# Cross-attention with layer norms and a capacity-limited top-2 mixture of experts

A Trainium2 kernel in raw Bass, and a series of changes to it. Each change is traced through the code, then its result is given.

The first phase walks 16 batches with `over_batches` as a software pipeline: one `step` handles the queries of batch i + 1, the row maxima and first scores of batch i, the rest of the softmax of batch i - 1, and the normalisation, routing and scatter of older batches. Pool scatters routed rows into `slots` by indirect DMA. The second phase takes eight experts in pairs with `over_experts`; each expert's ten slot tiles are split into `CHUNKS`, pass through gate, up and down products, and are scattered into `back[k]`. The tensor engine fills PSUM banks, the scalar engine does exponentials, Silu and copies, the vector engine does reductions, multiplies and weighting, and many buffers are doubled by parity. Counting semaphores alone order the engines, and each wait names the count that must have been reached.

## The inputs

The reference program's inputs, by name, type and shape:

~~~text
x: float32 [16, 256, 128]
ctx_1024: float32 [16, 64, 128]
mask_BxS2_ik0: int32 [16, 64]
L0_xattn_Wq: float32 [128, 128]
L0_xattn_Wk: float32 [128, 128]
L0_xattn_Wv: float32 [128, 128]
L0_xattn_Wo: float32 [128, 128]
L0_ffn_gate_w: float32 [8, 128]
L0_ffn_wi_gate: float32 [8, 512, 128]
L0_ffn_wi_up: float32 [8, 512, 128]
L0_ffn_wo: float32 [8, 128, 512]
~~~

## The kernel

This version passes the check below. Parts that the changes do not touch are left out, as marked.

~~~python
from contextlib import ExitStack
import concourse.bass as bass
import numpy as np
from concourse import mybir
F32 = mybir.dt.float32
F32R = mybir.dt.float32r
BF16 = mybir.dt.bfloat16
I32 = mybir.dt.int32
ALU = mybir.AluOpType
ACT = mybir.ActivationFunctionType
AX = mybir.AxisListType
P = 128
B, LQ, LK, D = 16, 256, 64, 128
HEADS, DPH = 16, 8
GROUPS, HG = 4, 4
TOKENS = B * LQ
TILES = TOKENS // P
E, F, TOPK = 8, 512, 2
CAP = int(TOKENS / E * 1.25)
ESLOTS = TOPK * CAP
SLOTS = E * ESLOTS
STILES = ESLOTS // P
ROW = 132
EPS = 1e-5
BIG = float(2.0 ** 127)
SCALE = DPH ** -0.5
ONE_ROW = 96
NROW = ONE_ROW + 1 + HEADS
FT = F // P
CHUNKS = [(0, 4), (4, 4), (8, 2)]
C_IDENT = 0
C_KMASK = C_IDENT + P
C_VMASK = C_KMASK + GROUPS * HG
C_REV = C_VMASK + 2 * P
C_BASE = C_REV + E
C_TRASH = C_BASE + TOPK * E
C_TOKEN = C_TRASH + TILES * TOPK
C_TRI = C_TOKEN + TILES
NCONST = C_TRI + P
# ... lines 40 to 64 left out
def program(nc, x, ctx, mask, wq, wk, wv, wo, gate, wgu, wdn, const, empty, zeros, out):
    slots = nc.dram_tensor("slots", [SLOTS + TOPK * TOKENS, ROW], F32, kind="Internal").ap()
    back = [nc.dram_tensor(f"back{k}", [TOKENS + ESLOTS, D], F32, kind="Internal").ap() for k in range(TOPK)]
    x_t = x.rearrange("(t p) d -> p t d", p=P)
    out_t = out.rearrange("(t p) d -> p t d", p=P)
    with ExitStack() as stack:
        def sb(name, shape, dt=F32, where=stack):
            return where.enter_context(nc.sbuf_tensor(name, shape, dt))
        def sem(name):
            return stack.enter_context(nc.semaphore(name))
        X = sb("X", [P, TILES, D])
        C = sb("C", [P, NCONST])
        W_RAW = [sb(f"w_raw{v}", [P, 2 * F + FT * D]) for v in range(2)]
        W_HI = [sb(f"w_hi{v}", [P, 2 * F], F32R) for v in range(2)]
        W_LO = [sb(f"w_lo{v}", [P, 2 * F], F32R) for v in range(2)]
        XL = [sb(f"xl{v}", [P, STILES, ROW]) for v in range(2)]
        IDX = [sb(f"idx{v}", [P, STILES], I32) for v in range(2)]
        part1 = ExitStack()
        def s1(name, shape, dt=F32):
            return sb(name, shape, dt, part1)
        TRI = s1("tri", [P, P], BF16)
        ONES = s1("ones", [P, P], BF16)
        CTX = s1("ctx", [P, B, 2, LK])
        CTXM = s1("ctxm", [P, B, LK])
        CTX_HI = s1("ctx_hi", [P, B * LK], F32R)
        CTX_LO = s1("ctx_lo", [P, B * LK], F32R)
        MASKI = s1("maski", [P, B, LK], I32)
        MASKF = s1("maskf", [P, B, LK])
        ANY = s1("any", [P, B])
        NW = D + GROUPS * 96
        WQK = s1("wqk", [P, NW])
        WQK_HI = s1("wqk_hi", [P, NW], F32R)
        WQK_LO = s1("wqk_lo", [P, NW], F32R)
        SEL_HI = s1("sel_hi", [P, GROUPS, 3, 32], F32R)
        SEL_LO = s1("sel_lo", [P, GROUPS, 3, 32], F32R)
        WV = s1("wv", [P, D])
        WO = s1("wo", [P, D])
        GATE = s1("gate", [P, E])
        KC = s1("kc", [P, B, GROUPS, LK])
        VALL = s1("vall", [P, B, D])
        STATS = s1("stats", [P, TILES, 6])
        MV = s1("mv", [P, TILES, 2])
        VE = s1("ve", [P, TILES])
        RSTD = s1("rstd", [P, TILES])
        HALF = s1("half", [P, TILES])
        XN = [s1(f"xn{v}", [P, 2, D]) for v in range(2)]
        XT_HI = [s1(f"xt_hi{v}", [P, LQ], F32R) for v in range(2)]
        XT_LO = [s1(f"xt_lo{v}", [P, LQ], F32R) for v in range(2)]
        Q_HI = s1("q_hi", [P, LQ], F32R)
        Q_LO = s1("q_lo", [P, LQ], F32R)
        QS = [s1(f"qs{v}", [P, GROUPS, LQ], F32R) for v in range(2)]
        KS = [s1(f"ks{v}", [P, GROUPS, HG * LK], F32R) for v in range(2)]
        V2 = [s1(f"v2{v}", [P, 2, GROUPS, 32]) for v in range(2)]
        MNEG = [s1(f"mneg{v}", [P, 2, 1 + HEADS]) for v in range(2)]
        PROBS = [s1(f"probs{v}", [P, GROUPS, 2, LQ]) for v in range(2)]
        LOGD = s1("logd", [P, LQ])
        GUESS = s1("guess", [P, LQ])
        ERR = s1("err", [P, LQ])
        RNEG = s1("rneg", [P, LQ])
        AT = s1("at", [P, LQ])
# ... lines 125 to 128 left out
        RALL = s1("rall", [P, TILES, ROW])
        RN = [s1(f"rn{v}", [P, 2, D]) for v in range(2)]
        X2T = [s1(f"x2t{v}", [P, LQ]) for v in range(2)]
        ROWS = [s1(f"rows{v}", [P, 2, ROW]) for v in range(2)]
        LOGIT = s1("logit", [P, 4, E])
# ... lines 134 to 137 left out
        TOP = s1("top", [P, TOPK, 4])
        CODE = s1("code", [P, TOPK, 4])
        OH = s1("oh", [P, 4, TOPK, E], BF16)
        SEEN = s1("seen", [P, TOPK * E], BF16)
        SEENF = s1("seenf", [P, TOPK * E])
        ADDED = s1("added", [P, TOPK * E])
        DELTA = s1("delta", [P, 4])
        EXPD = s1("expd", [P, 4])
        DEN = s1("den", [P, 4])
        RK = s1("rk", [P, 4, TOPK])
        SB = s1("sb", [P, 4, TOPK])
        OKAY = s1("okay", [P, 4, TOPK])
        SLOTF = s1("slotf", [P, 4, TOPK])
        SLOT = [s1(f"slot{v}", [P, 2 * TOPK], I32) for v in range(2)]
        part1.close()
        part2 = ExitStack()
        def s2(name, shape, dt=F32):
            return sb(name, shape, dt, part2)
        EX_HI = [s2(f"ex_hi{v}", [P, ESLOTS], F32R) for v in range(2)]
        EX_LO = [s2(f"ex_lo{v}", [P, ESLOTS], F32R) for v in range(2)]
        SG = [s2(f"sg{v}", [P, 512]) for v in range(2)]
        H = [s2(f"h{v}", [P, FT, 512]) for v in range(2)]
        YS = [s2(f"ys{v}", [P, 4, D]) for v in range(2)]
        part2.close()
        part3 = ExitStack()
        FB = [[sb(f"fb{k}{q}", [P, 8, D], F32, part3) for q in range(4)] for k in range(TOPK)]
        part3.close()
        BANK = [stack.enter_context(nc.psum_tensor(f"bank{i}", [P, 512], F32)) for i in range(8)]
        MX, ST, QP, DEN_PS, M0, M1 = BANK[0:2], BANK[2:4], BANK[4], BANK[5], BANK[6], BANK[7]
        OUT_PS = ST[1]
        GATE_PS, UP_PS, TB, Y_PS = BANK[0:2], BANK[2:4], BANK[4:6], BANK[6:8]
# ... lines 169 to 191 left out
        rk_used, slot_ready, rows_ready = sem("rk_used"), sem("slot_ready"), sem("rows_ready")
        rows_kept = sem("rows_kept")
        sent = [sem(f"sent{v}") for v in range(2)]
        xl_in = [sem(f"xl_in{v}") for v in range(2)]
        w_hi_ready, w_ready = sem("w_hi_ready"), sem("w_ready")
        tb_full, ex_hi_ready, ex_ready, idx_ready = sem("tb_full"), sem("ex_hi_ready"), sem("ex_ready"), sem("idx_ready")
        gu_full, sg_ready, h_ready, dn_full, y_ready = sem("gu_full"), sem("sg_ready"), sem("h_ready"), sem("dn_full"), sem("y_ready")
        returned = [sem(f"returned{v}") for v in range(2)]
        fb_in = [sem(f"fb_in{q}") for q in range(4)]
        add_step, out_ready, stored = sem("add_step"), sem("out_ready"), sem("stored")
        IDENT = C[:, C_IDENT:C_IDENT + P]
        KMASK = C[:, C_KMASK:C_VMASK]
        VMASK = C[:, C_VMASK:C_REV].rearrange("p (s g c) -> p s g c", s=2, g=GROUPS)
        def over_batches(eng, step):
            for i in range(-1, 8):
                step(0, i)
            with eng.Fori(4, 7) as it:
                step(it, 0)
                step(it, 1)
            for i in range(14, B + 6):
                step(0, i)
        def has(it, off, ahead):
            return not isinstance(it, int) or 0 <= off + ahead < B
        def wait(eng, s, value):
            if not isinstance(value, int) or value > 0:
                eng.wait_ge(s, value)
        def held(eng, value):
            return value if isinstance(value, int) else eng.to_reg(value)
        def over_experts(eng, pair):
            pair(0, False)
            with eng.Fori(1, E // 2 - 1) as it:
                pair(it, False)
            pair(E // 2 - 1, True)
        RETURNS = [[0, 0], [4, 0], [4, 4], [6, 4], [6, 8], [10, 8], [10, 10]]
        block = stack.enter_context(nc.Block())
        @block.sync
        def _(sp):
            sp.dma_start(C[:], const).then_inc(const_in, 16)
            sp.dma_start(MASKI[:].rearrange("p b k -> p (b k)"),
                         mask.rearrange("b k -> (b k)").rearrange("(a n) -> a n", a=1).to_broadcast([P, B * LK])
                         ).then_inc(mask_in, 16)
            sp.dma_start(CTX[:], ctx).then_inc(ctx_in, 16)
            sp.dma_start(WQK[:, 0:D], wq).then_inc(w_in, 16)
            sp.dma_start(WQK[:, D:], wk).then_inc(w_in, 16)
            sp.dma_start(WV[:], wv).then_inc(w_in, 16)
            sp.dma_start(WO[:], wo).then_inc(w_in, 16)
            sp.dma_start(GATE[:], gate).then_inc(w_in, 16)
            sp.wait_ge(setup, 5)
            sp.wait_ge(pool_setup, 1)
            for g in range(GROUPS):
                sp.dma_start(KC[ONE_ROW:ONE_ROW + 1, :, g, :], MASKF[ONE_ROW:ONE_ROW + 1]).then_inc(ext_in, 16)
            for e in range(E):
                sp.dma_start(slots[e * ESLOTS:(e + 1) * ESLOTS, :], empty).then_inc(filled, 16)
            for k in range(TOPK):
                for q in range(TOKENS // 1024):
                    sp.dma_start(back[k][q * 1024:(q + 1) * 1024, :], zeros).then_inc(filled, 16)
            for v in range(2):
                sp.dma_start(W_RAW[v][:, 0:2 * F], wgu[v]).then_inc(raw_in[v], 16)
                sp.dma_start(W_RAW[v][:, 2 * F:], wdn[v]).then_inc(raw_in[v], 16)
            for v in range(2):
                sp.wait_ge(sent[v], 64 * (B // 2))
            for v in range(2):
                sp.dma_start(XL[v][:], slots[v * ESLOTS:(v + 1) * ESLOTS, :].rearrange("(t p) c -> p t c", p=P)
                             ).then_inc(xl_in[v], 16)
            def pair(it, last):
                for v in range(2):
                    if last:
                        continue
                    sp.wait_ge(y_ready, 6 * it + 3 * v + 3)
                    e = 2 * it + (v + 2)
                    sp.dma_start(W_RAW[v][:, 0:2 * F], wgu[bass.ds(e, 1)].rearrange("a p f -> (a p) f")).then_inc(raw_in[v], 16)
                    sp.dma_start(W_RAW[v][:, 2 * F:], wdn[bass.ds(e, 1)].rearrange("a p f -> (a p) f")).then_inc(raw_in[v], 16)
                    sp.dma_start(XL[v][:], slots[bass.ds(e * ESLOTS, ESLOTS), :].rearrange("(t p) c -> p t c", p=P)
                                 ).then_inc(xl_in[v], 16)
            over_experts(sp, pair)
            for v in range(2):
                sp.wait_ge(returned[v], 16 * 10 * (E // 2))
            for q in range(4):
                for k in range(TOPK):
                    sp.dma_start(FB[k][q][:], back[k][q * 1024:(q + 1) * 1024, :].rearrange("(t p) d -> p t d", p=P)
                                 ).then_inc(fb_in[q], 16)
            for q in range(4):
                sp.wait_ge(out_ready, q + 1)
                sp.dma_start(out_t[:, 8 * q:8 * q + 8, :], X[:, 8 * q:8 * q + 8, :]).then_inc(stored, 16)
            sp.wait_ge(stored, 64)
        @block.gpsimd
        def _(pool):
            nc.gpsimd.memset(KC[ONE_ROW:, :, :, :], 1.0).then_inc(pool_setup, 1)
            pool.wait_ge(pool_setup, 1)
            nc.gpsimd.memset(HALF[:], -0.5).then_inc(pool_setup, 1)
            pool.wait_ge(pool_setup, 2)
            pool.wait_ge(ve_ready, 1)
            nc.gpsimd.tensor_tensor(RSTD[:], VE[:], HALF[:], ALU.pow).then_inc(rstd_ready, 1)
            pool.wait_ge(const_in, 16)
            nc.gpsimd.memset(SEL_HI[:, :, 1, :].bitcast(F32), 0.0)
            nc.gpsimd.memset(SEL_LO[:].bitcast(F32), 0.0).then_inc(pool_setup, 1)
            pool.wait_ge(pool_setup, 3)
            ident_g = IDENT.rearrange("p (g c) -> p g c", g=GROUPS)
            for part, sel in ((0, SEL_HI), (2, SEL_HI), (1, SEL_LO)):
                ins = nc.gpsimd.tensor_copy(sel[:, :, part, :], ident_g)
            ins.then_inc(pool_setup, 1)
            pool.wait_ge(const_in, 16)
            pool.wait_ge(k_used, 8)
            pool.wait_ge(ext_in, 64)
            pool.wait_ge(v_used, 4)
            def spread_keys(it, off, c):
                i = 2 * it + (off + c)
                v = (off + c) % 2
                wait(pool, st_full, 4 * i - 4)
                nc.gpsimd.tensor_tensor(
                    KS[v][0:NROW].rearrange("p g (h k) -> p g h k", h=HG),
                    KC[0:NROW, bass.ds(i, 1)].rearrange("p a g k -> p (a g) k").unsqueeze(2).to_broadcast([NROW, GROUPS, HG, LK]),
                    KMASK[0:NROW].rearrange("p (g h) -> p g h", g=GROUPS).unsqueeze(3).to_broadcast([NROW, GROUPS, HG, LK]),
                    ALU.mult).then_inc(ks_ready, 1)
            def spread_values(it, off):
                i = 2 * it + off
                wait(pool, pv_full, i - 1)
                nc.gpsimd.tensor_tensor(
                    V2[off % 2][:].rearrange("p s g c -> p s (g c)"),
                    VALL[:, bass.ds(i, 1), :].to_broadcast([P, 2, D]),
                    VMASK.rearrange("p s g c -> p s (g c)"), ALU.mult).then_inc(v2_ready, 1)
            def send(it, off, t):
                u = off % 2
                for k in range(TOPK):
                    nc.gpsimd.indirect_dma_start(
                        out=slots[:, :], out_offset=bass.IndirectOffsetOnAxis(ap=SLOT[u][:, TOPK * t + k:TOPK * t + k + 1], axis=0),
                        in_=ROWS[u][:, t, :], in_offset=None).then_inc(sent[u], 16)
            def step(it, off):
                i, u = 2 * it + off, off % 2
                if has(it, off, -2):
                    wait(pool, ve2_ready, i - 1)
                    nc.gpsimd.tensor_tensor(RSTD2[u][:], VE2[u][:], HALF[:, 0:2], ALU.pow).then_inc(rstd2_ready, 1)
                if has(it, off, -6):
                    ready = held(pool, i - 5)
                    pool.wait_ge(filled, 16 * (E + TOPK * TOKENS // 1024))
                    pool.wait_ge(slot_ready, ready)
                    pool.wait_ge(rows_ready, ready)
                    send(it, off, 0)
                if has(it, off, 1):
                    spread_keys(it, off, 1)
                if has(it, off, 0):
                    spread_values(it, off)
                if has(it, off, -6):
                    send(it, off, 1)
            over_batches(pool, step)
            def split_weights(e, v, loads):
                loaded, used = held(pool, 32 * loads), held(pool, 12 * e - 12)
                pool.wait_ge(const_in, 16)
                pool.wait_ge(raw_in[v], loaded)
                wait(pool, gu_full, used)
                nc.gpsimd.tensor_copy(W_HI[v][:], W_RAW[v][:, 0:2 * F]).then_inc(w_hi_ready, 1)
                pool.wait_ge(w_hi_ready, e + 1)
                nc.gpsimd.tensor_tensor(W_LO[v][:], W_RAW[v][:, 0:2 * F], W_HI[v][:].bitcast(F32), ALU.subtract
                                        ).then_inc(w_ready, 1)
            split_weights(0, 0, 1)
            def pair(it, last):
                for v in range(2):
                    if not (last and v == 1):
                        split_weights(2 * it + (v + 1), 1 - v, it + (v + 1))
                    for c, (t0, nt) in enumerate(CHUNKS):
                        n = 3 * v + c
                        rows = held(pool, 6 * it + (n + 1))
                        pool.wait_ge(filled, 16 * (E + TOPK * TOKENS // 1024))
                        pool.wait_ge(y_ready, rows)
                        for t in range(nt):
                            j = t0 + t
                            nc.gpsimd.indirect_dma_start(
                                out=back[j * P // CAP][:, :],
                                out_offset=bass.IndirectOffsetOnAxis(ap=IDX[v][:, j:j + 1], axis=0),
                                in_=YS[n % 2][:, t, :], in_offset=None).then_inc(returned[n % 2], 16)
            over_experts(pool, pair)
            for v in range(2):
                pool.wait_ge(returned[v], 16 * 10 * (E // 2))
        @block.scalar
        def _(act):
            nc.scalar.preload_act_table_set("natural_log_exp_and_others")
            for q in range(4):
                act.dma_start(X[:, 8 * q:8 * q + 8, :], x_t[:, 8 * q:8 * q + 8, :]).then_inc(x_in, 16)
            act.wait_ge(w_in, 80)
            nc.scalar.copy(WQK_HI[:], WQK[:]).then_inc(wsplit, 1)
            act.wait_ge(setup, 3)
            nc.scalar.copy(CTX_HI[:], CTXM[:].rearrange("p b k -> p (b k)")).then_inc(ctx_split, 1)
            for n in range(8):
                g, half = n // 2, n % 2
                act.wait_ge(k_full, n + 1)
                nc.scalar.copy(KC[0:96, 8 * half:8 * half + 8, g, :].bitcast(F32R),
                               MX[n % 2][0:96, :].rearrange("p (b k) -> p b k", k=LK)).then_inc(k_hi, 1)
            for n in range(4):
                act.wait_ge(v_full, n + 1)
                nc.scalar.copy(VALL[:, 4 * n:4 * n + 4, :], ST[n % 2][:].rearrange("p (b d) -> p b d", d=D)).then_inc(v_used, 1)
            def exps(it, off, c, j):
                i = 2 * it + (off + c)
                act.wait_ge(st_full, 4 * i + (j + 1))
                if j == 0:
                    wait(act, pv_full, i - 1)
                nc.scalar.activation(PROBS[(off + c) % 2][:, j].rearrange("p s q -> p (s q)"), ST[j % 2][:], ACT.Exp
                                     ).then_inc(p_ready, 1)
            def stack_queries(it, off, h):
                i, u = 2 * it + off, off % 2
                act.wait_ge(sel_full, 2 * i + (3 + h))
                if h == 0:
                    wait(act, st_full, 4 * i)
                nc.scalar.copy(QS[1 - u][0:96, 2 * h:2 * h + 2, :].rearrange("p g q -> p (g q)"), QP[0:96, :]).then_inc(qs_ready, 1)
            def step(it, off):
                i, u = 2 * it + off, off % 2
                if u == 1 and has(it, off, -5):
                    act.wait_ge(delta_ready, it + ((off - 5) // 2 + 1))
                    nc.scalar.activation(EXPD[:], DELTA[:], ACT.Exp).then_inc(expd_ready, 1)
                if has(it, off, 1):
                    act.wait_ge(tx_full, i + 2)
                    wait(act, q_full, i)
                    nc.scalar.copy(XT_HI[1 - u][:], M0[:, 0:LQ]).then_inc(xth_ready, 1)
                if has(it, off, -1):
                    exps(it, off, -1, 2)
                if has(it, off, -6):
                    act.wait_ge(slot_ready, i - 5)
                    act.wait_ge(rows_kept, i - 5)
                    wait(act, sent[u], 64 * it + 64 * ((off - 6) // 2))
                    nc.scalar.copy(ROWS[u][:], RALL[:, bass.ds(2 * i - 12, 2), :]).then_inc(rows_ready, 1)
                if has(it, off, -1):
                    exps(it, off, -1, 3)
                if has(it, off, 1):
                    act.wait_ge(q_full, i + 2)
                    nc.scalar.mul(Q_HI[:], M0[:, 0:LQ], SCALE).then_inc(qhi_ready, 1)
                if has(it, off, -2):
                    act.wait_ge(tx2_full, i - 1)
                    nc.scalar.copy(X2T[u][:], M1[:, 0:LQ]).then_inc(x2t_ready, 1)
                    nc.scalar.copy(RALL[:, bass.ds(2 * i - 4, 2), 0:D], RN[u][:]).then_inc(rows_kept, 1)
                if has(it, off, -1):
                    act.wait_ge(den_full, i)
                    nc.scalar.activation(LOGD[:], DEN_PS[:, 0:LQ], ACT.Ln).then_inc(logd_ready, 1)
                if has(it, off, 1):
                    stack_queries(it, off, 0)
                if has(it, off, -1):
                    act.wait_ge(logd_ready, i)
                    nc.scalar.activation(GUESS[:], LOGD[:], ACT.Exp, scale=-1.0).then_inc(guess_ready, 1)
                if has(it, off, 0):
                    act.wait_ge(mt_full, i + 1)
                    nc.scalar.copy(QS[u][ONE_ROW:NROW, :, :],
                                   M0[0:1 + HEADS, 0:LQ].unsqueeze(1).to_broadcast([1 + HEADS, GROUPS, LQ])).then_inc(aug_ready, 1)
                if has(it, off, 1):
                    stack_queries(it, off, 1)
                if has(it, off, 0):
                    exps(it, off, 0, 0)
                    exps(it, off, 0, 1)
            over_batches(act, step)
            def slots_hi(tn, v):
                for c, (t0, nt) in enumerate(CHUNKS):
                    act.wait_ge(tb_full, tn + (c + 1))
                    nc.scalar.copy(EX_HI[v][:, t0 * P:(t0 + nt) * P], TB[(3 * v + c) % 2][:, 0:nt * P]).then_inc(ex_hi_ready, 1)
            slots_hi(0, 0)
            def pair(it, last):
                for v in range(2):
                    for c, (t0, nt) in enumerate(CHUNKS):
                        for f in range(FT):
                            m = 12 * v + 4 * c + f
                            act.wait_ge(gu_full, 24 * it + (m + 1))
                            wait(act, h_ready, 24 * it + (m - 1))
                            nc.scalar.activation(SG[m % 2][:, 0:nt * P], GATE_PS[m % 2][:, 0:nt * P], ACT.Silu).then_inc(sg_ready, 1)
                    if not (last and v == 1):
                        slots_hi(6 * it + (3 * v + 3), 1 - v)
            over_experts(act, pair)
        @block.tensor
        def _(pe):
            def product3(ps, hi, lo, m_hi, m_lo):
                nc.tensor.matmul(ps, hi, m_hi, start=True, stop=False)
                nc.tensor.matmul(ps, lo, m_hi, start=False, stop=False)
                return nc.tensor.matmul(ps, hi, m_lo, start=False, stop=True)
# ... lines 460 to 469 left out
            for n in range(4):
                if n >= 2:
                    pe.wait_ge(v_used, n - 1)
                for b in range(4):
                    mm = nc.tensor.matmul(ST[n % 2][:, b * D:(b + 1) * D], CTX[:, 4 * n + b].rearrange("p a k -> p (a k)"), WV[:],
                                          start=True, stop=True)
                mm.then_inc(v_full, 1)
            pe.wait_ge(k_used, 8)
            pe.wait_ge(v_used, 4)
            pe.wait_ge(pool_setup, 4)
            def row_scores(it, off, m):
                i, u = 2 * it + off, off % 2
                t, b = m // 2, m % 2
                if m == 0:
                    pe.wait_ge(qs_ready, 2 * i + 2)
                    pe.wait_ge(ks_ready, i + 1)
                wait(pe, m_ready, 4 * i + (m - 1))
                for gg in range(2):
                    g = 2 * b + gg
                    mm = nc.tensor.matmul(MX[b][:, gg * HG * LK:(gg + 1) * HG * LK],
                                          QS[u][0:ONE_ROW + 1, g, t * P:(t + 1) * P], KS[u][0:ONE_ROW + 1, g, :],
                                          start=True, stop=True)
                mm.then_inc(mx_full, 1)
            def scores(it, off, c, j):
                i, u = 2 * it + (off + c), (off + c) % 2
                if j == 0:
                    pe.wait_ge(aug_ready, i + 1)
                wait(pe, p_ready, 4 * i + (j - 1))
                for s in range(2):
                    mm = nc.tensor.matmul(ST[j % 2][:, s * LQ:(s + 1) * LQ], KS[u][0:NROW, j, s * P:(s + 1) * P],
                                          QS[u][0:NROW, j, :], start=True, stop=True)
                mm.then_inc(st_full, 1)
            def select(it, off, h):
                i = 2 * it + off
                if h == 0:
                    pe.wait_ge(qlo_ready, i + 2)
                wait(pe, qs_ready, 2 * i + (2 + h))
                if h == 0 and off % 2 == 1 and has(it, off, -5):
                    pe.wait_ge(rk_used, it + ((off - 5) // 2 + 1))
                for gg in range(2):
                    g = 2 * h + gg
                    ps = QP[0:96, gg * LQ:(gg + 1) * LQ]
                    nc.tensor.matmul(ps, SEL_HI[:, g].rearrange("p a c -> p (a c)"), Q_HI[:], start=True, stop=False)
                    mm = nc.tensor.matmul(ps, SEL_LO[:, g].rearrange("p a c -> p (a c)"), Q_LO[:], start=False, stop=True)
                mm.then_inc(sel_full, 1)
            def values(it, off, what):
                v = (off + 1) % 2
                for s in range(2):
                    for g in range(GROUPS):
                        w = V2[v][:, s, g, :] if what == 0 else VMASK[:, s, g, :]
                        mm = nc.tensor.matmul((OUT_PS, DEN_PS)[what][32 * g:32 * g + 32, 0:LQ], w,
                                              PROBS[v][:, g, s, :], start=(s == 0), stop=(s == 1))
                return mm
            def step(it, off):
                i, u = 2 * it + off, off % 2
                if has(it, off, -1):
                    scores(it, off, -1, 2)
                if has(it, off, 1):
                    pe.wait_ge(xn_ready, i + 2)
                    wait(pe, qlo_ready, i + 1)
                    for t in range(2):
                        mm = nc.tensor.transpose(M0[:, t * P:(t + 1) * P], XN[1 - u][:, t, :], IDENT)
                    mm.then_inc(tx_full, 1)
                if has(it, off, 0):
                    row_scores(it, off, 0)
                if u == 1 and has(it, off, -5):
                    r = it + (off - 5) // 2
                    pe.wait_ge(oh_ready, r + 1)
                    n = TOPK * E
                    ranks = QP[:, 0:4 * n]
                    oh = OH[:].rearrange("p t k e -> p t (k e)")
                    nc.tensor.matmul(ranks, TRI[:], oh.rearrange("p t n -> p (t n)"), start=True, stop=False, skip_group_check=True)
                    for t in range(3):
                        nc.tensor.matmul(ranks[:, (t + 1) * n:], ONES[:], oh[:, t:t + 1, :].to_broadcast([P, 3 - t, n]),
                                         start=False, stop=False, skip_group_check=True)
                    nc.tensor.matmul(ranks, ONES[:], SEEN[:].unsqueeze(1).to_broadcast([P, 4, n]),
                                     start=False, stop=True, skip_group_check=True).then_inc(rk_full, 1)
                if has(it, off, -1):
                    scores(it, off, -1, 3)
                if has(it, off, 0):
                    row_scores(it, off, 1)
                if has(it, off, 1):
                    pe.wait_ge(xtl_ready, i + 2)
                    product3(M0[:, 0:LQ], WQK_HI[:, 0:D], WQK_LO[:, 0:D], XT_HI[1 - u][:], XT_LO[1 - u][:]).then_inc(q_full, 1)
                if has(it, off, 0):
                    row_scores(it, off, 2)
                if has(it, off, -2):
                    pe.wait_ge(rn_ready, i - 1)
                    pe.wait_ge(x1_ready, i - 1)
                    for t in range(2):
                        mm = nc.tensor.transpose(M1[:, t * P:(t + 1) * P], RN[u][:, t, :], IDENT)
                    mm.then_inc(tx2_full, 1)
                if has(it, off, -1):
                    pe.wait_ge(p_ready, 4 * i)
                    wait(pe, at_ready, i - 1)
                    values(it, off, 1).then_inc(den_full, 1)
                if has(it, off, 0):
                    row_scores(it, off, 3)
                if has(it, off, -2):
                    pe.wait_ge(x2t_ready, i - 1)
                    for t in range(2):
                        mm = nc.tensor.matmul(M1[:, t * E:(t + 1) * E], X2T[u][:, t * P:(t + 1) * P], GATE[:], start=True, stop=True)
                    mm.then_inc(lg_full, 1)
                if has(it, off, 1):
                    select(it, off, 0)
                if has(it, off, -1):
                    pe.wait_ge(v2_ready, i)
                    values(it, off, 0).then_inc(pv_full, 1)
                if has(it, off, 0):
                    pe.wait_ge(m_ready, 4 * i + 4)
                    for t in range(2):
                        mm = nc.tensor.transpose(M0[0:1 + HEADS, t * P:(t + 1) * P], MNEG[u][:, t, :], IDENT)
                    mm.then_inc(mt_full, 1)
                if has(it, off, 1):
                    select(it, off, 1)
                if has(it, off, -1):
                    pe.wait_ge(at_ready, i)
                    if has(it, off, -2):
                        pe.wait_ge(logit_ready, i - 1)
                    for t in range(2):
                        mm = nc.tensor.matmul(M1[:, t * D:(t + 1) * D], AT[:, t * P:(t + 1) * P], WO[:], start=True, stop=True)
                    mm.then_inc(wo_full, 1)
                if has(it, off, 0):
                    scores(it, off, 0, 0)
                    scores(it, off, 0, 1)
            over_batches(pe, step)
            def turn_slots(tn, loads, v):
                pe.wait_ge(xl_in[v], 16 * loads)
                for c, (t0, nt) in enumerate(CHUNKS):
                    wait(pe, ex_ready, tn + (c - 1))
                    for t in range(nt):
                        mm = nc.tensor.transpose(TB[(3 * v + c) % 2][:, t * P:(t + 1) * P], XL[v][:, t0 + t, 0:D], IDENT)
                    mm.then_inc(tb_full, 1)
            def down(it, n, v, nt):
                pe.wait_ge(h_ready, 24 * it + 4 * (n + 1))
                if n >= 2 or not isinstance(it, int):
                    wait(pe, y_ready, 6 * it + (n - 1))
                for t in range(nt):
                    for f in range(FT):
                        mm = nc.tensor.matmul(Y_PS[n % 2][:, t * D:(t + 1) * D], H[n % 2][:, f, t * P:(t + 1) * P],
                                              W_RAW[v][:, 2 * F + f * D:2 * F + (f + 1) * D], start=(f == 0), stop=(f == FT - 1))
                mm.then_inc(dn_full, 1)
            turn_slots(0, 1, 0)
            def pair(it, last):
                for v in range(2):
                    pe.wait_ge(w_ready, 2 * it + (v + 1))
                    for c, (t0, nt) in enumerate(CHUNKS):
                        n = 3 * v + c
                        pe.wait_ge(ex_ready, 6 * it + (n + 1))
                        cols = slice(t0 * P, (t0 + nt) * P)
                        for f in range(FT):
                            m = 4 * n + f
                            wait(pe, h_ready, 24 * it + (m - 1))
                            for ps, w0 in ((GATE_PS, 0), (UP_PS, F)):
                                w = slice(w0 + f * P, w0 + (f + 1) * P)
                                mm = product3(ps[m % 2][:, 0:nt * P], W_HI[v][:, w], W_LO[v][:, w], EX_HI[v][:, cols], EX_LO[v][:, cols])
                            mm.then_inc(gu_full, 1)
                            if f == 1 and c > 0:
                                down(it, n - 1, v, CHUNKS[c - 1][1])
                    if not (last and v == 1):
                        turn_slots(6 * it + (3 * v + 3), it + (v + 1), 1 - v)
                    down(it, 3 * v + 2, v, CHUNKS[2][1])
            over_experts(pe, pair)
        @block.vector
        def _(dve):
# ... lines 635 to 677 left out
            def norm(i, v):
                wait(dve, tx_full, i - 1)
                for t in range(2):
                    tile = 2 * i + t
                    ins = nc.vector.tensor_scalar(
                        XN[v][:, t, :], X[:, bass.ds(tile, 1), :].rearrange("p a d -> p (a d)"),
                        MV[:, bass.ds(tile, 1), 0], RSTD[:, bass.ds(tile, 1)], ALU.subtract, ALU.mult)
                ins.then_inc(xn_ready, 1)
            norm(0, 0)
            ROUTE = 20
            def row_max(it, off, m):
                i, u = 2 * it + off, off % 2
                t, b = m // 2, m % 2
                dve.wait_ge(mx_full, 4 * i + (m + 1))
                if m == 0:
                    wait(dve, mt_full, i - 1)
                nc.vector.tensor_reduce(MNEG[u][:, t, 1 + 8 * b:9 + 8 * b], MX[b][:].rearrange("p (h k) -> p h k", k=LK),
                                        AX.X, ALU.max, negate=True).then_inc(m_ready, 1)
            def link(r, step):
                dve.wait_ge(route_step, ROUTE * r + step)
# ... lines 698 to 771 left out
            def routing(it, off, part):
                if off % 2 == 0 and has(it, off, -4):
                    choose(it + (off - 4) // 2, part)
                elif off % 2 == 1 and has(it, off, -5):
                    place(it + (off - 5) // 2, part)
            def step(it, off):
# ... lines 778 to 843 left out
                if has(it, off, -5):
                    r = it + (off - 5) // 2
                    link(r, ROUTE)
                    wait(dve, sent[1 - u], 64 * r)
                    t = 1 - u
                    spare = C[:, bass.ds(8 * r + (C_TRASH + 4 * t), 2 * TOPK)].rearrange("p (t k) -> p t k", k=TOPK)
                    nc.vector.tensor_tensor(SLOT[t][:].rearrange("p (t k) -> p t k", k=TOPK), SLOTF[:, 2 * t:2 * t + 2, :], spare,
                                            ALU.add).then_inc(slot_ready, 1)
                if has(it, off, -1):
                    dve.wait_ge(wo_full, i)
                    xv = X[:, bass.ds(2 * i - 2, 2), :]
                    nc.vector.tensor_tensor(xv, M1[:, 0:2 * D].rearrange("p (t d) -> p t d", t=2), xv, ALU.add).then_inc(x1_ready, 1)
                    there = held(dve, i)
                    dve.wait_ge(x_in, 64)
                    dve.wait_ge(x1_ready, there)
                    for t in range(2):
                        ins = nc.vector.bn_stats(STATS2[1 - u][:, t, :], X[:, bass.ds(2 * i + (t - 2), 1), :].rearrange("p a d -> p (a d)"))
                    ins.then_inc(ln2_step, 1)
            over_batches(dve, step)
            def slots_lo(tn, v):
                for c, (t0, nt) in enumerate(CHUNKS):
                    cols = slice(t0 * P, (t0 + nt) * P)
                    dve.wait_ge(ex_hi_ready, tn + (c + 1))
                    nc.vector.tensor_tensor(EX_LO[v][:, cols], TB[(3 * v + c) % 2][:, 0:nt * P], EX_HI[v][:, cols].bitcast(F32),
                                            ALU.subtract).then_inc(ex_ready, 1)
            def tokens_of(v, loads):
                dve.wait_ge(xl_in[v], 16 * loads)
                nc.vector.tensor_copy(IDX[v][:], XL[v][:, :, D + 2]).then_inc(idx_ready, 1)
            def weigh(it, n, v):
                t0, nt = CHUNKS[n % 3]
                dve.wait_ge(dn_full, 6 * it + (n + 1))
                wait(dve, returned[n % 2], 160 * it + 16 * RETURNS[n][n % 2])
                for t in range(nt):
                    k = (t0 + t) * P // CAP
                    ins = nc.vector.tensor_scalar(YS[n % 2][:, t, :], Y_PS[n % 2][:, t * D:(t + 1) * D],
                                                  XL[v][:, t0 + t, D + k:D + k + 1], None, ALU.mult)
                ins.then_inc(y_ready, 1)
            slots_lo(0, 0)
            tokens_of(0, 1)
            def pair(it, last):
                for v in range(2):
                    for c, (t0, nt) in enumerate(CHUNKS):
                        n = 3 * v + c
                        for f in range(FT):
                            m = 4 * n + f
                            dve.wait_ge(sg_ready, 24 * it + (m + 1))
                            if f == 0:
                                wait(dve, dn_full, 6 * it + (n - 1))
                            nc.vector.tensor_tensor(H[n % 2][:, f, 0:nt * P], SG[m % 2][:, 0:nt * P], UP_PS[m % 2][:, 0:nt * P],
                                                    ALU.mult).then_inc(h_ready, 1)
                            if f == 2 and c > 0:
                                weigh(it, n - 1, v)
                    if not (last and v == 1):
                        slots_lo(6 * it + (3 * v + 3), 1 - v)
                    weigh(it, 3 * v + 2, v)
                    if not (last and v == 1):
                        for w in range(2):
                            wait(dve, returned[w], 160 * it + 16 * RETURNS[3 * v][w])
                        tokens_of(1 - v, it + (v + 1))
            over_experts(dve, pair)
# ... lines 904 to 909 left out
def kernel(**inputs):
# ... lines 911 to 914 left out
    def stacked(w):
        g = w.reshape(D, GROUPS, 1, 32)
        return np.ascontiguousarray(np.broadcast_to(g, (D, GROUPS, 3, 32)).reshape(D, GROUPS * 96))
# ... lines 918 to 935 left out
    args = [nc.dram_tensor(f"in_{n}", v.shape, mybir.dt.from_np(v.dtype), kind="ExternalInput").ap() for n, v in arrays.items()]
    args.append(nc.dram_tensor("out", (TOKENS, D), F32, kind="ExternalOutput").ap())
# ... lines 938 to 941 left out
~~~

## The check

Each version is built for the chip and then run in the instruction-level simulator with its race detector on. The run must end, and the outputs must be finite and agree with the reference within bounds. A version can fail by a data race (a PSUM bank conflict among them), a semaphore race, a deadlock, NaN or inf, wrong values, a read of memory that it has not written, or a refusal by the build. The simulator fills memory that was never written with NaN and refuses most reads of bytes that still belong to an earlier tile.

## Change 1, to the kernel above

~~~diff
--- before.py
+++ after.py
@@ -27,7 +27,7 @@
 ONE_ROW = 96
 NROW = ONE_ROW + 1 + HEADS
 FT = F // P
-CHUNKS = [(0, 4), (4, 4), (8, 2)]
+CHUNKS = [(0, 4), (4, 3), (7, 3)]
 C_IDENT = 0
 C_KMASK = C_IDENT + P
 C_VMASK = C_KMASK + GROUPS * HG
~~~

The change redivides an expert's ten slot tiles from chunks of four, four and two into chunks of four, three and three, leaving the rest as printed. Two things are to be checked: whether each RETURNS entry equals the number of scatters that pair has issued on that returned semaphore by then, and whether every column of TB, H and Y_PS that a chunk's consumer reads was written for that chunk.

Pool issues one scatter per tile, each adding 16 to `returned[n % 2]`. With sizes 4, 3, 3 the first pair puts chunk 0's four on `returned[0]`, chunk 1's three on `returned[1]` and chunk 2's three on `returned[0]`. Before chunk 3 the true counts are [7, 3], while the literal `RETURNS[3]` is [6, 4].

`weigh(it, 3, v)` at `it = 0` waits for `returned[1]` at 16 * 4 = 64, but chunk 1 delivers 48. The next scatters on that semaphore are chunk 3's, and Pool holds them at `pool.wait_ge(y_ready, rows)` with rows equal to 4. `y_ready` is 3 after chunks 0 to 2, and its fourth increment belongs to the `weigh` that is waiting. The circle is closed. With the vector engine held, `h_ready` stays at 19 and PE cannot start product 21, which needs 20.

The columns agree. `turn_slots`, `slots_hi`, `slots_lo`, `down` and `weigh` all take `nt` from `CHUNKS`, so each reader covers exactly the 512 or 384 columns written for its chunk. Only the table is out of step with the scatters.

Verdict: it deadlocks.

Result: the version deadlocked.

~~~text
DeadlockException: Deadlock detected!
simulate(): machine quiescent with 22 timeline(s) still parked — deadlock:
  core 0 I-1377: parked on SemWait { wait: SyncWait { sync_type: semaphore, id: 172, ant_name: Some("gu_full"), wait_mode: sem_ge_imm, wait_value: Some(22), wait_reg: None }, receive_overhead_ns: 4 }
  core 0 I-2960: parked on DeviceAcquire { device: Engine { engine: PE, component: WAIT_STAGE }, role: OTHER, parts: DeviceParts { mask: 65535, mode: 0 } }
  core 0 I-2960: parked on SemWait { wait: SyncWait { sync_type: semaphore, id: 174, ant_name: Some("h_ready"), wait_mode: sem_ge_imm, wait_value: Some(20), wait_reg: None }, receive_overhead_ns: 29 }
  core 0 I-2961: parked on DeviceAcquire { device: Engine { engine: PE, component: WAIT_STAGE }, role: OTHER, parts: DeviceParts { mask: 65535, mode: 0 } }
[cut]
~~~

## Change 2, to the kernel above

~~~diff
--- before.py
+++ after.py
@@ -195,7 +195,8 @@
         xl_in = [sem(f"xl_in{v}") for v in range(2)]
         w_hi_ready, w_ready = sem("w_hi_ready"), sem("w_ready")
         tb_full, ex_hi_ready, ex_ready, idx_ready = sem("tb_full"), sem("ex_hi_ready"), sem("ex_ready"), sem("idx_ready")
-        gu_full, sg_ready, h_ready, dn_full, y_ready = sem("gu_full"), sem("sg_ready"), sem("h_ready"), sem("dn_full"), sem("y_ready")
+        g_full, u_full = sem("g_full"), sem("u_full")
+        sg_ready, h_ready, dn_full, y_ready = sem("sg_ready"), sem("h_ready"), sem("dn_full"), sem("y_ready")
         returned = [sem(f"returned{v}") for v in range(2)]
         fb_in = [sem(f"fb_in{q}") for q in range(4)]
         add_step, out_ready, stored = sem("add_step"), sem("out_ready"), sem("stored")
@@ -222,7 +223,7 @@
             with eng.Fori(1, E // 2 - 1) as it:
                 pair(it, False)
             pair(E // 2 - 1, True)
-        RETURNS = [[0, 0], [4, 0], [4, 4], [6, 4], [6, 8], [10, 8], [10, 10]]
+        RETURNS = [[sum(CHUNKS[m % 3][1] for m in range(n) if m % 2 == w) for w in range(2)] for n in range(7)]
         block = stack.enter_context(nc.Block())
         @block.sync
         def _(sp):
@@ -338,7 +339,7 @@
                 loaded, used = held(pool, 32 * loads), held(pool, 12 * e - 12)
                 pool.wait_ge(const_in, 16)
                 pool.wait_ge(raw_in[v], loaded)
-                wait(pool, gu_full, used)
+                wait(pool, u_full, used)
                 nc.gpsimd.tensor_copy(W_HI[v][:], W_RAW[v][:, 0:2 * F]).then_inc(w_hi_ready, 1)
                 pool.wait_ge(w_hi_ready, e + 1)
                 nc.gpsimd.tensor_tensor(W_LO[v][:], W_RAW[v][:, 0:2 * F], W_HI[v][:].bitcast(F32), ALU.subtract
@@ -445,7 +446,7 @@
                     for c, (t0, nt) in enumerate(CHUNKS):
                         for f in range(FT):
                             m = 12 * v + 4 * c + f
-                            act.wait_ge(gu_full, 24 * it + (m + 1))
+                            act.wait_ge(g_full, 24 * it + (m + 1))
                             wait(act, h_ready, 24 * it + (m - 1))
                             nc.scalar.activation(SG[m % 2][:, 0:nt * P], GATE_PS[m % 2][:, 0:nt * P], ACT.Silu).then_inc(sg_ready, 1)
                     if not (last and v == 1):
@@ -522,8 +523,6 @@
                 return mm
             def step(it, off):
                 i, u = 2 * it + off, off % 2
-                if has(it, off, -1):
-                    scores(it, off, -1, 2)
                 if has(it, off, 1):
                     pe.wait_ge(xn_ready, i + 2)
                     wait(pe, qlo_ready, i + 1)
@@ -532,6 +531,8 @@
                     mm.then_inc(tx_full, 1)
                 if has(it, off, 0):
                     row_scores(it, off, 0)
+                if has(it, off, -1):
+                    scores(it, off, -1, 2)
                 if u == 1 and has(it, off, -5):
                     r = it + (off - 5) // 2
                     pe.wait_ge(oh_ready, r + 1)
@@ -619,11 +620,11 @@
                         cols = slice(t0 * P, (t0 + nt) * P)
                         for f in range(FT):
                             m = 4 * n + f
-                            wait(pe, h_ready, 24 * it + (m - 1))
-                            for ps, w0 in ((GATE_PS, 0), (UP_PS, F)):
+                            for ps, w0, read, full in ((GATE_PS, 0, sg_ready, g_full), (UP_PS, F, h_ready, u_full)):
+                                wait(pe, read, 24 * it + (m - 1))
                                 w = slice(w0 + f * P, w0 + (f + 1) * P)
                                 mm = product3(ps[m % 2][:, 0:nt * P], W_HI[v][:, w], W_LO[v][:, w], EX_HI[v][:, cols], EX_LO[v][:, cols])
-                            mm.then_inc(gu_full, 1)
+                                mm.then_inc(full, 1)
                             if f == 1 and c > 0:
                                 down(it, n - 1, v, CHUNKS[c - 1][1])
                     if not (last and v == 1):
@@ -887,6 +888,7 @@
                         for f in range(FT):
                             m = 4 * n + f
                             dve.wait_ge(sg_ready, 24 * it + (m + 1))
+                            dve.wait_ge(u_full, 24 * it + (m + 1))
                             if f == 0:
                                 wait(dve, dn_full, 6 * it + (n - 1))
                             nc.vector.tensor_tensor(H[n % 2][:, f, 0:nt * P], SG[m % 2][:, 0:nt * P], UP_PS[m % 2][:, 0:nt * P],
~~~

The change splits gu_full into g_full and u_full, frees GATE_PS by sg_ready, issues scores(it, off, -1, 2) after row_scores(it, off, 0), and computes RETURNS from CHUNKS. Two things are to be checked: whether every access to GATE_PS, UP_PS and W_HI is still ordered by the semaphore now waited on, and whether row_scores(it, off, 0) can finish without that step's group 2 scores.

PE writes `GATE_PS[m % 2]` once `sg_ready` counts the Silu of product m - 2, that bank's previous reader; Silu m waits for `g_full` at m + 1. `UP_PS[m % 2]` is written once `h_ready` counts multiply m - 2, and multiply m waits for `u_full` at m + 1 besides `sg_ready`. For `W_HI`, Pool waits for `u_full` at 12 * e - 12, the 3 * 4 products of every expert through e - 2. Up follows gate, and the Trainium skill's page "PSUM — Partial Sum Buffer" states that matmuls complete in program order, so both reads of the old weights are over.

`row_scores(it, off, 0)` needs `qs_ready` and `ks_ready` from `stack_queries` and `spread_keys` for batch i. Those wait for `st_full` at 4 * i - 4, whereas the delayed group 2 is increment 4 * i - 1. PE's preceding step already waited for `m_ready` at 4 * i.

Group 2 then finds its operands intact, since that `QS` and `KS` pair is rewritten only after `st_full` reaches 4 * i. The computed `RETURNS` gives the literal's seven pairs for sizes 4, 4, 2.

Verdict: it passes the check.

Result: the version passed the check.

## Change 3, to the kernel above

~~~diff
--- before.py
+++ after.py
@@ -428,7 +428,7 @@
                 if has(it, off, 0):
                     act.wait_ge(mt_full, i + 1)
                     nc.scalar.copy(QS[u][ONE_ROW:NROW, :, :],
-                                   M0[0:1 + HEADS, 0:LQ].unsqueeze(1).to_broadcast([1 + HEADS, GROUPS, LQ])).then_inc(aug_ready, 1)
+                                   M0[0:1 + HEADS, LQ:2 * LQ].unsqueeze(1).to_broadcast([1 + HEADS, GROUPS, LQ])).then_inc(aug_ready, 1)
                 if has(it, off, 1):
                     stack_queries(it, off, 1)
                 if has(it, off, 0):
@@ -504,8 +504,6 @@
                 if h == 0:
                     pe.wait_ge(qlo_ready, i + 2)
                 wait(pe, qs_ready, 2 * i + (2 + h))
-                if h == 0 and off % 2 == 1 and has(it, off, -5):
-                    pe.wait_ge(rk_used, it + ((off - 5) // 2 + 1))
                 for gg in range(2):
                     g = 2 * h + gg
                     ps = QP[0:96, gg * LQ:(gg + 1) * LQ]
~~~

The change makes the copy into QS[u][ONE_ROW:NROW] read M0 columns LQ to 2 * LQ, and removes the rk_used wait from select. Two things are to be checked: whether the M0 columns read are those that the MNEG transposes counted by mt_full wrote, and whether the vector engine's read of the ranks in QP is finished before select writes QP.

The transposes counted by `mt_full` write `M0[0:1 + HEADS, t * P:(t + 1) * P]` for t = 0 and 1, that is 17 partitions by columns 0 to 255. The copy waits for `mt_full` at i + 1 and now reads `LQ:2 * LQ`, columns 256 to 511. The other two writers of M0 in PE's step, the `XN` transposes and the query `product3` into `M0[:, 0:LQ]`, also stop at column 255. In step 0 the copy for batch 0 therefore reads half a bank that none of them has written. The check refuses that, and a chip would feed whatever an earlier kernel left there into the rows of `QS[u]` meant for the negated maxima.

The ranks occupy `QP[:, 0:4 * n]`, columns 0 to 63, and `select` writes `QP[0:96, 0:512]`. With the `rk_used` wait removed, `select` waits only for `qlo_ready` and `qs_ready`, and neither counts the rank reads. This second gap opens only where `has(it, off, -5)` holds on an odd step, first at off = 5. The M0 read comes five steps sooner.

Verdict: it reads memory that it has not written, or goes out of bounds.

Result: the version read memory that it had not written, or went out of bounds.

~~~text
RuntimeError: Attempt to read data for psum tensor bank6 (id: 7) accessed memory that's uninitialized
~~~
